# A change to a kernel

A Trainium2 kernel in Tile for eight cores. Each change is traced through the code before it is run; then its result is given, and at the end why.

## The inputs

From the reference program:

~~~python
kernel_name = 'mk_prb_d1_jaxref_r4_21e582'
~~~

The reference program's inputs, by name, type and shape, before any split over the cores:

~~~text
L0_attn_x: bfloat16 [4, 1024, 256]
L0_attn_Wq: bfloat16 [256, 256]
L0_attn_bq: bfloat16 [256]
L0_attn_Wk: bfloat16 [256, 256]
L0_attn_bk: bfloat16 [256]
L0_attn_Wv: bfloat16 [256, 256]
L0_attn_bv: bfloat16 [256]
L0_attn_Wo: bfloat16 [256, 256]
L0_attn_bo: bfloat16 [256]
L0_ffn_Wr: bfloat16 [256, 8]
L0_ffn_W1: bfloat16 [8, 256, 1024]
L0_ffn_b1: bfloat16 [8, 1024]
L0_ffn_W2: bfloat16 [8, 1024, 256]
L0_ffn_b2: bfloat16 [8, 256]
~~~

## The kernel

This version passes the check below. Parts that the changes do not touch are left out, as marked.

~~~python
import numpy as np
import ml_dtypes
from contextlib import ExitStack
from concourse import mybir
import concourse.bass as bass
F32 = mybir.dt.float32
BF = mybir.dt.bfloat16
I32 = mybir.dt.int32
U32 = mybir.dt.uint32
ACT = mybir.ActivationFunctionType
ALU = mybir.AluOpType
AX = mybir.AxisListType
ET = mybir.EngineType
GROUPS = [list(range(8))]
ALL8 = ("core_a", "core_b", "hbm")
GELU_AT = 40
BOUND = (70.0 * 16.0) ** 2
def input_shard_spec():
    return {
        "L0_ffn_W1": (ALL8, None, None),
        "L0_ffn_b1": (ALL8, None),
        "L0_ffn_W2": (ALL8, None, None),
        "L0_ffn_b2": (ALL8, None),
    }
def _constants():
    b = ml_dtypes.bfloat16
    p = np.arange(128)
    ident = np.eye(128)
    upper = (p[:, None] < p[None, :]).astype(np.float32)
    iota = np.broadcast_to(p[None, :], (128, 128))
    perm = np.zeros((2, 128, 128))
# ... lines 32 to 39 left out
    cb = np.concatenate([ident, upper, iota, perm[0], perm[1], blk, col, row], axis=1)
    cf = np.zeros((128, 96), np.float32)
# ... lines 42 to 60 left out
    rope = np.tile(rope, (8, 1, 1))
    return cb.astype(b), cf, rope.astype(b)
def kernel(tc, ins, outs):
    nc = tc.nc
    V, S, P, T, D = nc.vector, nc.scalar, nc.gpsimd, nc.tensor, nc.sync
    x_all = ins["L0_attn_x"][:, :, :].flatten_outer_dims()
# ... lines 67 to 72 left out
    NOSYNC = mybir.DependencyInfo(mybir.DependencyClass.NoSync, mybir.DependencyReason.DATA)
    with ExitStack() as es:
        sb = es.enter_context(tc.sbuf_pool(name="sb", bufs=1))
        wk = es.enter_context(tc.sbuf_pool(name="wk", bufs=3))
        nmp = es.enter_context(tc.sbuf_pool(name="nm", bufs=1))
        pp = es.enter_context(tc.sbuf_pool(name="pp", bufs=8))
        dr = es.enter_context(tc.tile_pool(name="dr", bufs=1, space=bass.MemoryType.DRAM))
        psS = es.enter_context(tc.psum_pool(name="psS", bufs=2))
        psA = es.enter_context(tc.psum_pool(name="psA", bufs=1))
        psM = es.enter_context(tc.psum_pool(name="psM", bufs=2))
        psC = es.enter_context(tc.psum_pool(name="psC", bufs=1))
        x8 = sb.tile([128, 8, 256], BF, name="x8")
        cb = sb.tile([128, 768], BF, name="cb")
        ident, upper, iota = cb[:, 0:128], cb[:, 128:256], cb[:, 256:384]
        perm = [cb[:, 384:512], cb[:, 512:640]]
        blk = cb[:, 640:672]
        wr = sb.tile([128, 2, 8], BF, name="wr")
        W = {nm: sb.tile([128, 2, 256], BF, name="w_" + nm) for nm in ("Wq", "Wk", "Wv")}
        WS = {nm: sb.tile([128, 2, 256], BF, name="ws_" + nm) for nm in ("Wq", "Wk")}
        brow = sb.tile([3, 256], BF, name="brow")
        brs = sb.tile([3, 256], BF, name="brs")
        rope = sb.tile([128, 2, 1024], BF, name="rope")
        cf = sb.tile([128, 96], F32, name="cf")
        bos = sb.tile([1, 2, 256], BF, name="bos")
        wo = sb.tile([128, 2, 256], BF, name="wo")
        w1 = sb.tile([128, 2, 1024], BF, name="w1")
        w2 = sb.tile([128, 8, 256], BF, name="w2")
        b1h = sb.tile([128, 8], BF, name="b1h")
        mhalf = sb.tile([128, 4], F32, name="mhalf")
        ones = sb.tile([128, 128], BF, name="ones")
        mv = sb.tile([128, 8, 2], F32, name="mv")
        rstd = sb.tile([128, 8], F32, name="rstd")
        nmr = sb.tile([128, 8], F32, name="nmr")
        xn = sb.tile([128, 8, 256], BF, name="xn")
        xnT = sb.tile([128, 2, 1024], BF, name="xnT")
        xT = sb.tile([128, 2, 512], BF, name="xT")
        warm = sb.tile([128, 2], F32, name="warm")
        bc = sb.tile([128, 2, 6], F32, name="bc")
        bvs = sb.tile([128, 2], BF, name="bvs")
        a2a_i = sb.tile([128, 8, 12], F32, name="a2a_i")
        a2a_o = sb.tile([128, 8, 12], F32, name="a2a_o")
        pay = sb.tile([128, 32, 7], BF, name="pay")
        one64 = sb.tile([128, 64], F32, name="one64")
        vv = sb.tile([128, 8, 16, 32], BF, name="vv")
        dense = dr.tile([4096, 256], BF, name="dense")
        z = sb.tile([128, 2048], BF, name="z")
        mxc = sb.tile([128, 2], F32, name="mxc")
        def wload(eng, tile, nm):
            eng.dma_start(out=tile[:], in_=ins[nm][:, :].rearrange("(c p) n -> p c n", p=128))
        def swap_pairs(copy, dst, src):
            a = src.rearrange("p (n two) -> p n two", two=2)
            o = dst.rearrange("p (n two) -> p n two", two=2)
            for i in range(2):
                copy(o[:, :, i], a[:, :, 1 - i])
        def flat(t):
            return t[:].rearrange("p c n -> p (c n)")
        def bn(t):
            st = wk.tile([128, 6], F32, name="st")
            V.bn_stats(st[:], x8[:, t, :])
            return st
        def aggr(t, st):
            V.bn_aggr(mv[:, t, :], st[:])
        def inv_std(hh):
            ve = wk.tile([128, 4], F32, name="ve")
            sl = slice(4 * hh, 4 * hh + 4)
            V.tensor_scalar(ve[:], mv[:, sl, 1], 1e-5, None, op0=ALU.add)
            P.tensor_tensor(rstd[:, sl], ve[:], mhalf[:], op=ALU.pow)
        def stats(hh):
            ts = range(4 * hh, 4 * hh + 4)
            prev = None
            for t in ts:
                st = bn(t)
                if prev is not None:
                    aggr(t - 1, prev)
                prev = st
            aggr(4 * hh + 3, prev)
            inv_std(hh)
        def neg_mean(hh, eng):
            sl = slice(4 * hh, 4 * hh + 4)
            if eng is V:
                V.scalar_tensor_tensor(nmr[:, sl], in0=mv[:, sl, 0], scalar=-1.0, in1=rstd[:, sl], op0=ALU.mult, op1=ALU.mult)
            else:
                P.tensor_tensor(nmr[:, sl], mv[:, sl, 0], rstd[:, sl], op=ALU.mult)
                P.tensor_scalar(nmr[:, sl], nmr[:, sl], -1.0, None, op0=ALU.mult)
        def xnorm(t, eng):
            eng.tensor_scalar(xn[:, t, :], x8[:, t, :], rstd[:, t:t + 1], nmr[:, t:t + 1], op0=ALU.mult, op1=ALU.add)
        def transposes(pool, tag, src, t0, copies):
            pt = pool.tile([128, 2, 512], BF, name=tag)
            for t in range(4):
                for c in range(2):
                    T.transpose(pt[:, c, 128 * t:128 * t + 128], src[:, t0 + t, 128 * c:128 * c + 128], ident)
            for c, copy in enumerate(copies):
                copy(c, pt)
        order = es.enter_context(ExitStack())
        order.enter_context(tc.manual_schedule(engines={ET.DVE, ET.Pool, ET.Activation, ET.SP}))
        if True:
# ... lines 169 to 172 left out
            wload(S, W["Wk"], "L0_attn_Wk")
            for i, nm in enumerate(("bq", "bk", "bv")):
                D.dma_start(out=brow[i:i + 1, :], in_=ins["L0_attn_" + nm][:].rearrange("(o n) -> o n", o=1))
            V.memset(warm[:], 0.0)
            P.memset(mhalf[:], -0.5)
            P.memset(ones[:], 1.0)
            P.memset(mxc[:], 0.0)
            P.memset(one64[:], 1.0)
            S.activation(warm[:, 0:1], warm[:, 1:2], ACT.Exp)
            D.dma_start(out=rope[:], in_=rope_d[:, :, bass.ds(half * 512, 1024)])
            D.dma_start(out=cf[:], in_=cf_d[:, :])
            D.dma_start(out=x8[:, 4:8, :], in_=x_all[bass.ds((pid // 2) * 1024 + (1 - half) * 512, 512), :].rearrange("(t p) d -> p t d", p=128))
            wload(D, W["Wv"], "L0_attn_Wv")
            D.dma_start(out=b1h[:], in_=ins["L0_ffn_b1"][0, :].rearrange("(p c) -> p c", p=128))
            D.dma_start(out=bos[:, 0, :], in_=ins["L0_attn_bo"][:].rearrange("(o n) -> o n", o=1))
            D.dma_start(out=bos[:, 1, :], in_=ins["L0_ffn_b2"][:, :])
            wload(D, wo, "L0_attn_Wo")
            D.dma_start(out=w1[:], in_=ins["L0_ffn_W1"][0, :, :].rearrange("(c p) n -> p c n", p=128))
            D.dma_start(out=w2[:], in_=ins["L0_ffn_W2"][0, :, :].rearrange("(p c) n -> p c n", p=128))
# ... lines 192 to 195 left out
            lg = psC.tile([128, 5, 8], F32, name="c")
# ... lines 197 to 201 left out
            bps = psM.tile([128, 2, 6], F32, name="m")
# ... lines 203 to 207 left out
            csum = wk.tile([128, 1, 8], F32, name="csum")
            lo = sb.tile([128, 4, 8], F32, name="lo")
            mx = wk.tile([128, 4], F32, name="mx")
            sm = wk.tile([128, 4], F32, name="sm")
            rc = wk.tile([128, 4], F32, name="rc")
            ex = sb.tile([128, 4, 8], F32, name="ex")
# ... lines 214 to 232 left out
            transposes(psS, "s", xn, 0, [lambda c, pt: S.copy(xnT[:, 0, 0:512], pt[:, 0, :]), lambda c, pt: V.tensor_copy(xnT[:, 1, 0:512], pt[:, 1, :])])
            with tc.collective(replica_groups=GROUPS, shared_outs=[a2a_o[:]], sems=1) as cc:
                (r,) = cc.sems
                inc = cc.remote_dma_broadcast_einops(a2a_o[:], a2a_i[:], remote_sem=r, rearrange="R p S f -> S p R f")
                cc.wait_inc(r, inc, acquire=[a2a_o[:]])
            stats(1)
            neg_mean(1, P)
            for t in range(4, 8):
                xnorm(t, P)
            P.memset(vv[:, :, :, 16:32], 1.0)
            P.memset(z[:], 0.0)
            for i in range(4):
                D.dma_start(out=dense[:].rearrange("(p q) d -> p (q d)", p=128)[:, i * 2048:(i + 1) * 2048], in_=z[:])
        NS = [4, 2, 4, 2]
        kg = [sb.tile([128, 1024], BF, name="kg%d" % g) for g in range(4)]
        qs = [sb.tile([128, NS[g], 512], BF, name="qs%d" % g) for g in range(4)]
        qf = [sb.tile([128, 512], BF, name="qf%d" % t) for t in range(2)]
        kf = [sb.tile([128, 1024], BF, name="kf%d" % t) for t in range(2)]
        tt = {}
        def proj(nm, t, sl, pool, act=False):
            n = sl.stop - sl.start
            if pool is psS:
                pab = psS.tile([128, 2, 512], F32, name="s")
                pa, pb = pab[:, 0, 0:n], pab[:, 1, 0:n]
            elif n == 256:
                pab = psM.tile([128, 2, 256], F32, name="m")
                pa, pb = pab[:, 0, :], pab[:, 1, :]
            else:
                pa = psM.tile([128, 512], F32, name="m")[:]
                pb = psM.tile([128, 512], F32, name="m")[:]
            for wt, ps in ((W["W" + nm], pa), (WS["W" + nm], pb)):
                for c in range(2):
                    T.matmul(ps, lhsT=wt[:, c, 128 * t:128 * t + 128], rhs=xnT[:, c, sl], start=(c == 0), stop=(c == 1))
            t1 = wk.tile([128, 512], BF, name="t1")[:, 0:n]
            t2 = wk.tile([128, 512], BF, name="t2")[:, 0:n]
            i = "qkv".index(nm)
            tt[nm] = (t1, t2)
            for k, (ps, to) in enumerate(((pa, t1), (pb, t2))):
                bias = bc[:, t, 3 * k + i:3 * k + i + 1]
                if act:
                    S.activation(to, ps, ACT.Identity, bias=bias)
                    V.tensor_tensor(to, to, rope[:, k, sl], op=ALU.mult)
                else:
                    V.scalar_tensor_tensor(to, in0=ps, scalar=bias, in1=rope[:, k, sl], op0=ALU.add, op1=ALU.mult)
                yield
        def kproj(t, hh, pool, eng, act=False):
            sl = slice(512 * hh, 512 * hh + 512)
            yield from proj("k", t, sl, pool, act)
            t1, t2 = tt["k"]
            eng.tensor_tensor(kf[t][:, sl], t1, t2, op=ALU.add)
            if eng is V:
                yield
            for a in range(2):
                eng.tensor_scalar(kg[2 * t + a][:, sl], kf[t][:, sl], cf[:, a:a + 1], cf[:, 2 + a:3 + a], op0=ALU.mult, op1=ALU.add)
                if eng is V:
                    yield
        def qproj(t, qb, pool):
            sl = slice(256 * qb, 256 * qb + 256)
            yield from proj("q", t, sl, pool)
            t1, t2 = tt["q"]
            V.tensor_tensor(qf[t][:, sl], t1, t2, op=ALU.add)
            yield
            n = 0
            for a in range(2):
                g = 2 * t + a
                for s in range(NS[g]):
                    c = (8 + 4 * a + s) if NS[g] == 4 else (4 + 2 * a + s)
                    V.tensor_scalar(qs[g][:, s, sl], qf[t][:, sl], cf[:, c:c + 1], None, op0=ALU.mult)
                    n += 1
                    if n % 2 == 0:
                        yield
        def vproj(k2):
            ps = psM.tile([128, 2, 256], F32, name="m")
            for i in range(2):
                for c in range(2):
                    T.matmul(ps[:, i, :], lhsT=xnT[:, c, 128 * (2 * k2 + i):128 * (2 * k2 + i) + 128], rhs=W["Wv"][:, c, :], start=(c == 0), stop=(c == 1))
            V.tensor_copy(vv[:, 2 * k2:2 * k2 + 2, :, 0:16], ps[:].rearrange("p k (h i) -> p k h i", h=16))
            yield
        def other_half():
            transposes(psM, "m", xn, 4, [lambda c, pt: S.copy(xnT[:, :, 512:1024], pt[:])])
            return iter(())
        def chain(*makers):
            for m in makers:
                yield from m()
        filler = chain(
            lambda: vproj(0), lambda: vproj(1), lambda: kproj(0, 1, psM, P), lambda: vproj(2), lambda: vproj(3),
            lambda: qproj(1, 0, psM), lambda: kproj(1, 0, psM, P), lambda: kproj(1, 1, psM, P),
            lambda: qproj(0, 1, psM), lambda: qproj(1, 1, psM))
        def fill(n=1):
            for _ in range(n):
                next(filler, None)
        def run(g):
            for _ in g:
                pass
        run(kproj(0, 0, psS, V, act=True))
        run(qproj(0, 0, psS))
        other_half()
        sc = sb.tile([128, 8, 4], F32, name="sc")
        V.tensor_copy(sc[:], a2a_o[:, :, 0:4])
        scv = sc[:].rearrange("p r t -> p (r t)")
        hi_i = sb.tile([128, 32], I32, name="hi_i")
        lo_i = sb.tile([128, 32], I32, name="lo_i")
        V.tensor_single_scalar(hi_i[:], scv.bitcast(I32), 15, op=ALU.logical_shift_right)
        V.tensor_single_scalar(lo_i[:], scv.bitcast(I32), 32767, op=ALU.bitwise_and)
        key1 = sb.tile([128, 32], F32, name="key1")
        V.tensor_copy(key1[:], hi_i[:])
        key2 = sb.tile([128, 32], F32, name="key2")
        V.tensor_copy(key2[:], lo_i[:])
        b732 = [128, 7, 32]
        def search(key, name):
            thr = sb.tile([128, 1], F32, name=name)
            V.memset(thr[:], 0.0)
            for k in range(5):
                st = cf[:, 16 + 7 * k:23 + 7 * k]
                ge = wk.tile(b732, BF, name="ge")
                V.scalar_tensor_tensor(ge[:], in0=key[:].unsqueeze(1).to_broadcast(b732), scalar=thr[:], in1=st.unsqueeze(2).to_broadcast(b732), op0=ALU.subtract, op1=ALU.is_ge)
                cnt = wk.tile([128, 7], BF, name="cnt")
                with nc.allow_low_precision("counts up to 32 are exact in bf16"):
                    V.tensor_reduce(cnt[:], ge[:], axis=AX.X, op=ALU.add)
                tot = psC.tile([128, 7], F32, name="c")
                T.matmul(tot[:], lhsT=ones[:], rhs=cnt[:], start=True, stop=True)
                fill()
                junk = wk.tile([128, 7], F32, name="junk")
                n = wk.tile([128, 1], F32, name="n")
                V.tensor_scalar(junk[:], tot[:], 1023.5, None, op0=ALU.is_ge, op1=ALU.add, accum_out=n[:])
                V.scalar_tensor_tensor(thr[:], in0=n[:], scalar=float(2 ** (12 - 3 * k)), in1=thr[:], op0=ALU.mult, op1=ALU.add)
            return thr
        h_t = search(key1, "h_t")
        dlt = sb.tile([128, 32], F32, name="dlt")
        V.tensor_scalar(dlt[:], key1[:], h_t[:], 1.0, op0=ALU.subtract, op1=ALU.min)
        V.tensor_scalar(dlt[:], dlt[:], -1.0, 32768.0, op0=ALU.max, op1=ALU.mult)
        V.tensor_tensor(key2[:], key2[:], dlt[:], op=ALU.add)
        l_t = search(key2, "l_t")
        ind = sb.tile([128, 2, 32], BF, name="ind")
        V.tensor_scalar(ind[:, 0, :], key2[:], l_t[:], None, op0=ALU.is_gt)
        V.tensor_scalar(ind[:, 1, :], key2[:], l_t[:], None, op0=ALU.is_equal)
        indf = ind[:].rearrange("p a c -> p (a c)")
        pf = psC.tile([128, 2, 64], F32, name="c")
        T.matmul(pf[:, 0, :], lhsT=upper, rhs=indf, start=True, stop=True)
        T.matmul(pf[:, 1, :], lhsT=ones[:], rhs=indf, start=True, stop=True)
        cs = sb.tile([128, 64], F32, name="cs")
        fill()
        V.tensor_tensor_scan(cs[:], one64[:], pf[:, 1, :], initial=0.0, op0=ALU.mult, op1=ALU.add)
        V.tensor_tensor(cs[:], cs[:], pf[:, 1, :], op=ALU.subtract)
        V.tensor_tensor(cs[:], cs[:], pf[:, 0, :], op=ALU.add)
        V.scalar_tensor_tensor(cs[:], in0=cs[:], scalar=-4096.0, in1=indf, op0=ALU.add, op1=ALU.mult)
        posi = sb.tile([128, 32], I32, name="posi")
        V.scalar_tensor_tensor(posi[:], in0=cs[:, 0:32], scalar=4096.0, in1=cs[:, 32:64], op0=ALU.add, op1=ALU.add)
        pl_i = sb.tile([128, 2, 32], I32, name="pl_i")
        V.tensor_single_scalar(pl_i[:, 0, :], posi[:], 127, op=ALU.bitwise_and)
        V.tensor_single_scalar(pl_i[:, 1, :], posi[:], 7, op=ALU.logical_shift_right)
        fill()
        plf = sb.tile([128, 2, 32], BF, name="plf")
        V.tensor_copy(plf[:], pl_i[:])
        pay3 = pay[:].rearrange("p (r t) k -> p r t k", r=8)
        P.tensor_copy(pay[:, :, 0], cb[:, 704:736])
        P.tensor_copy(pay[:, :, 1], cb[:, 672:704])
        P.tensor_copy(pay3[:, :, :, 2], a2a_o[:, :, 0:4])
        for k in range(2):
            src = a2a_o[:, :, 4 + 4 * k:8 + 4 * k]
            P.tensor_copy(pay3[:, :, :, 3 + 2 * k], src)
            P.tensor_tensor(pay3[:, :, :, 4 + 2 * k], src, pay3[:, :, :, 3 + 2 * k], op=ALU.subtract)
        ohh = sb.tile([128, 32, 8], BF, name="ohh")
        V.tensor_tensor(ohh[:], plf[:, 1, :].unsqueeze(2).to_broadcast([128, 32, 8]), iota[:, 0:8].unsqueeze(1).to_broadcast([128, 32, 8]), op=ALU.is_equal)
        rhs = sb.tile([128, 32, 7, 8], BF, name="rhs")
        idp = psC.tile([128, 56], F32, name="c")
        for q in range(4):
            cs8 = slice(8 * q, 8 * q + 8)
            b88 = [128, 8, 7, 8]
            V.tensor_tensor(rhs[:, cs8], pay[:, cs8].unsqueeze(3).to_broadcast(b88), ohh[:, cs8].unsqueeze(2).to_broadcast(b88), op=ALU.mult)
            oh = wk.tile([128, 8, 128], BF, name="oh")
            b8 = [128, 8, 128]
            V.tensor_tensor(oh[:], plf[:, 0, cs8].unsqueeze(2).to_broadcast(b8), iota.unsqueeze(1).to_broadcast(b8), op=ALU.is_equal)
            for i in range(8):
                c = 8 * q + i
                T.matmul(idp[:], lhsT=oh[:, i, :], rhs=rhs[:, c, :, :].rearrange("p k h -> p (k h)"), start=(c == 0), stop=(c == 31))
        ids = sb.tile([128, 7, 8], F32, name="ids")
        V.tensor_copy(ids[:], idp[:].rearrange("p (k h) -> p k h", k=7))
        tok = sb.tile([128, 8], U32, name="tok")
        V.scalar_tensor_tensor(tok[:], in0=ids[:, 1, :], scalar=128.0, in1=ids[:, 0, :], op0=ALU.mult, op1=ALU.add)
        gat = ids[:, 2, :]
        rn = sb.tile([128, 2, 8], F32, name="rn")
        V.tensor_tensor(rn[:], ids[:, 3:7:2, :], ids[:, 4:7:2, :], op=ALU.add)
        run(filler)
        P.tensor_copy(bvs[:], bc[:, :, 2])
        nk = psM.tile([128, 512], F32, name="m")
        nq = psM.tile([64, 512], F32, name="m")
        for t in range(2):
            for hh in range(2):
                sq = wk.tile([128, 512], BF, name="sq")
                P.tensor_tensor(sq[:], kf[t][:, 512 * hh:512 * hh + 512], kf[t][:, 512 * hh:512 * hh + 512], op=ALU.mult)
                o = 64 * t + 32 * hh
                T.matmul(nk[o:o + 32, :], lhsT=blk, rhs=sq[:], start=True, stop=True)
            sq = wk.tile([128, 512], BF, name="sq")
# ... lines 427 to 430 left out
        mxb = sb.tile([128, 2], BF, name="mxb")
        V.tensor_scalar(mxb[:], mxc[:], 1e18, None, op0=ALU.min)
        mt = psM.tile([1, 2, 128], F32, name="m")
        for i in range(2):
            T.matmul(mt[:, i, :], lhsT=mxb[:, i:i + 1], rhs=ident, start=True, stop=True)
        m2 = sb.tile([1, 2], F32, name="m2")
        V.tensor_reduce(m2[:], mt[:], axis=AX.X, op=ALU.max)
        flag = sb.tile([1, 1], I32, name="flag")
        V.tensor_scalar(flag[:], m2[:, 0:1], m2[:, 1:2], BOUND, op0=ALU.mult, op1=ALU.is_gt)
        fl = nc.values_load(flag[0:1, 0:1], engines=[ET.PE, ET.Activation, ET.DVE], min_val=0, max_val=1)
        oT = [[sb.tile([128, 2, 256], BF, name="oT%d%d" % (qb, t)) for t in range(2)] for qb in range(2)]
        shuf = [16 + i % 16 for i in range(32)]
        state = {"last": None, "acc": None, "pend": []}
        def scores(qb, g, kc):
            s = psS.tile([128, 4, 256], F32, name="s")
            for b in range(2):
                lo_, hi_ = (0, 128) if NS[g] == 4 else (64 * b, 64 * b + 64)
                sl = slice(2 * b, 2 * b + 2) if NS[g] == 4 else slice(0, 2)
                T.matmul(s[:, 2 * b:2 * b + 2, :], lhsT=kg[g][lo_:hi_, 128 * kc:128 * kc + 128], rhs=qs[g][lo_:hi_, sl, 256 * qb:256 * qb + 256], start=True, stop=True)
            p = pp.tile([128, 4, 256], BF, name="p")
            state["last"] = S.activation(p[:], s[:], ACT.Exp, scale=0.0625)
            state["pend"].append((qb, g, kc, p))
        def pv():
            qb, g, kc, p = state["pend"].pop(0)
            t, a = g // 2, g % 2
            if a == 0 and kc == 0:
                state["acc"] = psA.tile([128, 2, 256], F32, name="acc")
            acc = state["acc"]
            for j in range(4):
                i = T.matmul(acc[32 * j:32 * j + 32, a, :], lhsT=vv[:, kc, 8 * t + 2 * j + a, :], rhs=p[:, j, :], start=(a == 0 and kc == 0), stop=(kc == 7), skip_group_check=True)
                if kc == 0 and a == 0:
                    state[j] = i
                if kc == 0 and a == 1:
                    tc.add_manual_dep(i.ins, state[j].ins.name, NOSYNC, reason="the bank's first write clears its flags")
            if a == 1 and kc == 7:
                normalise(qb, t, acc)
        def normalise(qb, t, acc):
            accs = nmp.tile([128, 512], F32, name="accs")
            V.tensor_copy(accs[:], acc[:].rearrange("p a n -> p (a n)"))
            rs = nmp.tile([128, 512], F32, name="rs")
            V.stream_shuffle(rs[:], accs[:], mask=shuf)
            r32 = nmp.tile([128, 512], F32, name="r32")
            V.reciprocal(r32[:], rs[:])
            V.tensor_tensor(oT[qb][t][:].rearrange("p a n -> p (a n)"), accs[:], r32[:], op=ALU.mult)
        def attend(units, hook=None):
            for i, u in enumerate(units):
                scores(*u)
                if len(state["pend"]) >= 4:
                    pv()
                    pv()
                if hook is not None:
                    hook(i)
        def flush():
            while state["pend"]:
                pv()
        def units(qb):
            return [(qb, 2 * t + a, kc) for t in range(2) for kc in range(8) for a in range(2)]
        attend(units(0))
        flush()
        order.close()
        with tc.If(fl > 0):
            for g in range(4):
                a, ns = g % 2, NS[g]
                for qt in range(4):
                    mxr = wk.tile([128, 4], F32, name="mxr")
                    for j in range(4):
                        s = psS.tile([128, 1024], F32, name="s")
# ... lines 498 to 501 left out
                    neg = wk.tile([128, 4, 2], BF, name="neg")
                    V.tensor_scalar(neg[:, :, 0], mxr[:], -1.0, None, op0=ALU.mult)
                    V.scalar_tensor_tensor(neg[:, :, 1], in0=mxr[:], scalar=-1.0, in1=neg[:, :, 0], op0=ALU.mult, op1=ALU.subtract)
                    for s_ in range(ns):
                        pad = wk.tile([128, 4, 32], BF, name="pad")
# ... lines 507 to 509 left out
                        tr = psM.tile([128, 128], F32, name="m")
                        T.matmul(tr[:], lhsT=pad[:].rearrange("p j i -> p (j i)"), rhs=ident, start=True, stop=True)
                        sl = qs[g][:, s_, 128 * qt:128 * qt + 128]
                        V.tensor_tensor(sl, sl, tr[:], op=ALU.add)
            attend(units(0))
            flush()
        resid = sb.tile([128, 4, 256], F32, name="resid")
        cvec = sb.tile([128, 256], F32, name="cvec")
        cps = psM.tile([128, 256], F32, name="m")
        for c in range(2):
            T.matmul(cps[:], lhsT=bvs[:, c:c + 1].to_broadcast([128, 128]), rhs=wo[:, c, :], start=(c == 0), stop=False)
        T.matmul(cps[:], lhsT=ones[0:1, :], rhs=bos[:, 0, :], start=False, stop=True)
        V.tensor_copy(cvec[:], cps[:])
        for t in range(4):
            P.tensor_tensor(resid[:, t, :], cvec[:], x8[:, t, :], op=ALU.add)
        wog = sb.tile([128, 4, 256], BF, name="wog")
        for t in range(2):
            ps = psM.tile([128, 2, 256], F32, name="m")
            for a in range(2):
                T.matmul(ps[:, a, :], lhsT=perm[a], rhs=wo[:, t, :], start=True, stop=True)
            V.tensor_copy(wog[:, 2 * t:2 * t + 2, :], ps[:])
        xs = [sb.tile([128, 256], BF, name="xs%d" % s) for s in range(8)]
        XT = sb.tile([128, 2, 1024], BF, name="XT")
        for s in range(8):
            P.indirect_dma_start(out=xs[s][:], out_offset=None, in_=x_all, in_offset=bass.IndirectOffsetOnAxis(ap=tok[:, s:s + 1], axis=0))
        b1s = sb.tile([128, 8], F32, name="b1s")
        V.tensor_copy(b1s[:], b1h[:])
        hT = sb.tile([128, 8, 1024], BF, name="hT")
        rsb = sb.tile([128, 8, 4, 256], BF, name="rsb")
        def prep(s):
            xg = wk.tile([128, 256], BF, name="xg")
            V.tensor_scalar(xg[:], xs[s][:], rn[:, 0, s:s + 1], rn[:, 1, s:s + 1], op0=ALU.mult, op1=ALU.add)
            pt = psM.tile([128, 2, 128], BF, name="m")
            for c in range(2):
                T.transpose(pt[:, c, :], xg[:, 128 * c:128 * c + 128], ident)
            V.tensor_copy(XT[:, :, 128 * s:128 * s + 128], pt[:])
        def ffn_up():
            prev = state["last"]
            for c in range(8):
                u = psS.tile([128, 1024], F32, name="s")
                for h in range(2):
                    for k in range(2):
                        T.matmul(u[:, 512 * h:512 * h + 512], lhsT=w1[:, k, c:1024:8], rhs=XT[:, k, 512 * h:512 * h + 512], start=(k == 0), stop=(k == 1))
                i = S.activation(hT[:, c, :], u[:], ACT.Gelu, bias=b1s[:, c:c + 1])
                tc.add_manual_dep(i.ins, prev.ins.name, NOSYNC, reason="table order")
                prev = i
            return prev
        scat = []
        def down(s):
            y = psM.tile([128, 256], F32, name="m")
            for c in range(8):
                T.matmul(y[:], lhsT=hT[:, c, 128 * s:128 * s + 128], rhs=w2[:, c, :], start=(c == 0), stop=False)
            T.matmul(y[:], lhsT=ones[0:1, :], rhs=bos[:, 1, :], start=False, stop=True)
            ys = sb.tile([128, 256], BF, name="ys%d" % s)
            V.tensor_scalar(ys[:], y[:], gat[:, s:s + 1], None, op0=ALU.mult)
            i = P.indirect_dma_start(out=dense[:], out_offset=bass.IndirectOffsetOnAxis(ap=tok[:, s:s + 1], axis=0), in_=ys[:], in_offset=None)
            for q in scat:
                tc.declare_no_dep(i.ins, q.ins, reason="slots hold distinct tokens")
            scat.append(i)
        def combine():
            with tc.collective(replica_groups=GROUPS, shared_outs=[rsb[:]], shared_ins=[dense[:]], sems=1) as cc:
                (r,) = cc.sems
                inc = cc.remote_dma_broadcast_einops(rsb[:], dense[:], remote_sem=r, rearrange="R (S t p) n -> S p R t n", sizes=dict(t=4, p=128))
                cc.wait_inc(r, inc, acquire=[rsb[:]])
        fps = {}
        def out_pre(qb):
            ps = psM.tile([128, 2, 256], F32, name="m")
            fps[qb] = ps
            for i in range(2):
                for r in range(8):
                    T.matmul(ps[:, i, :], lhsT=ident, rhs=rsb[:, r, 2 * qb + i, :], start=(i == 0 and r == 0), stop=False, skip_group_check=True)
        of = outs[0][:, :, :].flatten_outer_dims().rearrange("(r t p) d -> p r t d", r=8, t=4, p=128)
        def out_post(qb):
            ps = fps[qb]
            for t in range(2):
                for a in range(2):
                    for i in range(2):
                        T.matmul(ps[:, i, :], lhsT=oT[qb][t][:, a, 128 * i:128 * i + 128], rhs=wog[:, 2 * t + a, :], start=False, stop=(t == 1 and a == 1), skip_group_check=True)
            fin = sb.tile([128, 2, 256], BF, name="fin%d" % qb)
            V.tensor_tensor(fin[:], ps[:], resid[:, 2 * qb:2 * qb + 2, :], op=ALU.add)
            every = sb.tile([128, 8, 512], BF, name="every%d" % qb)
            with tc.collective(replica_groups=GROUPS, shared_outs=[every[:]], sems=1) as cc:
                (r,) = cc.sems
                inc = cc.remote_dma_broadcast_einops(every[:], fin[:].rearrange("p t d -> p (t d)"), remote_sem=r, repeat="R p f -> S p R f")
                cc.wait_inc(r, inc, acquire=[every[:]])
            for r in range(8):
                (D if r % 2 else S).dma_start(out=of[:, r, 2 * qb:2 * qb + 2], in_=every[:, r, :].rearrange("p (t d) -> p t d", t=2))
        for s in range(8):
            prep(s)
        def hook(i):
            n = 32 + i + 1
            if n == GELU_AT:
                state["glast"] = ffn_up()
            if n == GELU_AT + 1:
                tc.add_manual_dep(state["last"].ins, state["glast"].ins.name, NOSYNC, reason="table order")
            if GELU_AT < n <= GELU_AT + 8:
                down(n - GELU_AT - 1)
            if n == GELU_AT + 8:
                combine()
        attend(units(1), hook)
        out_pre(0)
        out_post(0)
        out_pre(1)
        flush()
        out_post(1)
~~~

## The check

Each version is built for the chip and then run in the instruction-level simulator with its race detector on. The run must end, and the outputs must be finite and agree with the reference within bounds. A version can fail by a data race, a semaphore race, a deadlock, NaN or inf, wrong values, a read of memory that it has not written, or a refusal by the build. The simulator fills memory that was never written with NaN and refuses most reads of bytes that still belong to an earlier tile. Tile gives a tile its slot at its first write; tiles of one tag take their slots in the order in which the code first writes them, while other ready work may be reordered; a deadlock over slots is found when the kernel is built.

## Change 1, to the kernel above

~~~diff
--- before.py
+++ after.py
@@ -1,3 +1,4 @@
+from collections import deque
 import numpy as np
 import ml_dtypes
 from contextlib import ExitStack
@@ -13,7 +14,7 @@
 ET = mybir.EngineType
 GROUPS = [list(range(8))]
 ALL8 = ("core_a", "core_b", "hbm")
-GELU_AT = 40
+N_A = 40
 BOUND = (70.0 * 16.0) ** 2
 def input_shard_spec():
     return {
@@ -178,6 +179,8 @@
             P.memset(ones[:], 1.0)
             P.memset(mxc[:], 0.0)
             P.memset(one64[:], 1.0)
+            P.memset(z[:], 0.0)
+            P.memset(vv[:, :, :, 16:32], 1.0)
             S.activation(warm[:, 0:1], warm[:, 1:2], ACT.Exp)
             D.dma_start(out=rope[:], in_=rope_d[:, :, bass.ds(half * 512, 1024)])
             D.dma_start(out=cf[:], in_=cf_d[:, :])
@@ -239,8 +242,6 @@
             neg_mean(1, P)
             for t in range(4, 8):
                 xnorm(t, P)
-            P.memset(vv[:, :, :, 16:32], 1.0)
-            P.memset(z[:], 0.0)
             for i in range(4):
                 D.dma_start(out=dense[:].rearrange("(p q) d -> p (q d)", p=128)[:, i * 2048:(i + 1) * 2048], in_=z[:])
         NS = [4, 2, 4, 2]
@@ -280,27 +281,18 @@
             yield from proj("k", t, sl, pool, act)
             t1, t2 = tt["k"]
             eng.tensor_tensor(kf[t][:, sl], t1, t2, op=ALU.add)
-            if eng is V:
-                yield
             for a in range(2):
                 eng.tensor_scalar(kg[2 * t + a][:, sl], kf[t][:, sl], cf[:, a:a + 1], cf[:, 2 + a:3 + a], op0=ALU.mult, op1=ALU.add)
-                if eng is V:
-                    yield
-        def qproj(t, qb, pool):
+        def qproj(t, qb, pool, eng):
             sl = slice(256 * qb, 256 * qb + 256)
             yield from proj("q", t, sl, pool)
             t1, t2 = tt["q"]
-            V.tensor_tensor(qf[t][:, sl], t1, t2, op=ALU.add)
-            yield
-            n = 0
+            eng.tensor_tensor(qf[t][:, sl], t1, t2, op=ALU.add)
             for a in range(2):
                 g = 2 * t + a
                 for s in range(NS[g]):
                     c = (8 + 4 * a + s) if NS[g] == 4 else (4 + 2 * a + s)
-                    V.tensor_scalar(qs[g][:, s, sl], qf[t][:, sl], cf[:, c:c + 1], None, op0=ALU.mult)
-                    n += 1
-                    if n % 2 == 0:
-                        yield
+                    eng.tensor_scalar(qs[g][:, s, sl], qf[t][:, sl], cf[:, c:c + 1], None, op0=ALU.mult)
         def vproj(k2):
             ps = psM.tile([128, 2, 256], F32, name="m")
             for i in range(2):
@@ -308,25 +300,97 @@
                     T.matmul(ps[:, i, :], lhsT=xnT[:, c, 128 * (2 * k2 + i):128 * (2 * k2 + i) + 128], rhs=W["Wv"][:, c, :], start=(c == 0), stop=(c == 1))
             V.tensor_copy(vv[:, 2 * k2:2 * k2 + 2, :, 0:16], ps[:].rearrange("p k (h i) -> p k h i", h=16))
             yield
-        def other_half():
-            transposes(psM, "m", xn, 4, [lambda c, pt: S.copy(xnT[:, :, 512:1024], pt[:])])
-            return iter(())
-        def chain(*makers):
-            for m in makers:
-                yield from m()
-        filler = chain(
-            lambda: vproj(0), lambda: vproj(1), lambda: kproj(0, 1, psM, P), lambda: vproj(2), lambda: vproj(3),
-            lambda: qproj(1, 0, psM), lambda: kproj(1, 0, psM, P), lambda: kproj(1, 1, psM, P),
-            lambda: qproj(0, 1, psM), lambda: qproj(1, 1, psM))
+        queue = deque()
         def fill(n=1):
-            for _ in range(n):
-                next(filler, None)
+            while n > 0 and queue:
+                if next(queue[0][1], queue) is queue:
+                    queue.popleft()
+                else:
+                    n -= 1
+        def ensure(*keys):
+            while any(k == key for k, _ in queue for key in keys):
+                fill()
         def run(g):
             for _ in g:
                 pass
+        oT = [[sb.tile([128, 2, 256], BF, name="oT%d%d" % (qb, t)) for t in range(2)] for qb in range(2)]
+        shuf = [16 + i % 16 for i in range(32)]
+        state = {"last": None, "acc": None, "n": 0}
+        pend = deque()
+        ALLU = [(0, 2 * t + a, kc) for t in range(2) for kc in range(8) for a in range(2)]
+        ALLU += [(1, a, kc) for kc in range(8) for a in range(2)]
+        ALLU += [(1, 2 + a, kc) for a in range(2) for kc in range(8)]
+        def scores(qb, g, kc):
+            ensure(("k", g // 2, kc // 4), ("q", g // 2, qb))
+            s = psS.tile([128, 4, 256], F32, name="s")
+            for b in range(2):
+                lo_, hi_ = (0, 128) if NS[g] == 4 else (64 * b, 64 * b + 64)
+                sl = slice(2 * b, 2 * b + 2) if NS[g] == 4 else slice(0, 2)
+                T.matmul(s[:, 2 * b:2 * b + 2, :], lhsT=kg[g][lo_:hi_, 128 * kc:128 * kc + 128], rhs=qs[g][lo_:hi_, sl, 256 * qb:256 * qb + 256], start=True, stop=True)
+            p = pp.tile([128, 4, 256], BF, name="p")
+            state["last"] = S.activation(p[:], s[:], ACT.Exp, scale=0.0625)
+            pend.append((qb, g, kc, p))
+        def pv(redo=False):
+            qb, g, kc, p = pend.popleft()
+            ensure(("v", kc // 2))
+            t, a = g // 2, g % 2
+            if a == 0 and kc == 0 and not redo:
+                state["acc"] = psA.tile([128, 2, 256], F32, name="acc")
+            acc = state["acc"]
+            for j in range(4):
+                i = T.matmul(acc[32 * j:32 * j + 32, a, :], lhsT=vv[:, kc, 8 * t + 2 * j + a, :], rhs=p[:, j, :], start=(a == 0 and kc == 0), stop=(kc == 7), skip_group_check=True)
+                if kc == 0 and a == 0:
+                    state[j] = i
+                if kc == 0 and a == 1:
+                    tc.add_manual_dep(i.ins, state[j].ins.name, NOSYNC, reason="the bank's first write clears its flags")
+            if kc == 7 and (qb, t) == (1, 1):
+                run(normalise(qb, t, acc, a, a + 1))
+            elif kc == 7 and a == 1:
+                g = normalise(qb, t, acc, 0, 2)
+                if redo or qb == 1:
+                    run(g)
+                else:
+                    queue.appendleft((("n", qb, t), g))
+        def normalise(qb, t, acc, a0, a1):
+            n = 256 * (a1 - a0)
+            accs = nmp.tile([128, 512], F32, name="accs")
+            rs = nmp.tile([128, 512], F32, name="rs")
+            r32 = nmp.tile([128, 512], F32, name="r32")
+            src = acc[:, a0:a1, :].rearrange("p a n -> p (a n)")
+            if n == 512:
+                V.tensor_copy(accs[:, 0:n], src)
+                src = accs[:, 0:n]
+                yield
+            V.stream_shuffle(rs[:, 0:n], src, mask=shuf)
+            yield
+            for c in range(0, n, 128):
+                V.reciprocal(r32[:, c:c + 128], rs[:, c:c + 128])
+                yield
+            V.tensor_tensor(oT[qb][t][:, a0:a1, :].rearrange("p a n -> p (a n)"), src, r32[:, 0:n], op=ALU.mult)
+            yield
+        def att(n=1, redo=False):
+            for _ in range(n):
+                if state["n"] == len(ALLU):
+                    return
+                scores(*ALLU[state["n"]])
+                state["n"] += 1
+                if len(pend) >= 4:
+                    pv(redo)
+                    pv(redo)
+        def flush(redo=False):
+            while pend:
+                pv(redo)
         run(kproj(0, 0, psS, V, act=True))
-        run(qproj(0, 0, psS))
-        other_half()
+        run(qproj(0, 0, psS, V))
+        att(1)
+        transposes(psM, "m", xn, 4, [lambda c, pt: S.copy(xnT[:, :, 512:1024], pt[:])])
+        att(1)
+        todo = (("v", 0), ("k", 0, 1), ("v", 1), ("v", 2), ("q", 1, 0), ("k", 1, 0), ("v", 3), ("k", 1, 1), ("q", 0, 1), ("q", 1, 1))
+        for key in todo:
+            if key[0] == "v":
+                queue.append((key, vproj(key[1])))
+            else:
+                queue.append((key, (kproj if key[0] == "k" else qproj)(key[1], key[2], psM, P)))
         sc = sb.tile([128, 8, 4], F32, name="sc")
         V.tensor_copy(sc[:], a2a_o[:, :, 0:4])
         scv = sc[:].rearrange("p r t -> p (r t)")
@@ -352,11 +416,20 @@
                 tot = psC.tile([128, 7], F32, name="c")
                 T.matmul(tot[:], lhsT=ones[:], rhs=cnt[:], start=True, stop=True)
                 fill()
+                att(2)
                 junk = wk.tile([128, 7], F32, name="junk")
                 n = wk.tile([128, 1], F32, name="n")
                 V.tensor_scalar(junk[:], tot[:], 1023.5, None, op0=ALU.is_ge, op1=ALU.add, accum_out=n[:])
                 V.scalar_tensor_tensor(thr[:], in0=n[:], scalar=float(2 ** (12 - 3 * k)), in1=thr[:], op0=ALU.mult, op1=ALU.add)
             return thr
+        pay3 = pay[:].rearrange("p (r t) k -> p r t k", r=8)
+        P.tensor_copy(pay[:, :, 0], cb[:, 704:736])
+        P.tensor_copy(pay[:, :, 1], cb[:, 672:704])
+        P.tensor_copy(pay3[:, :, :, 2], a2a_o[:, :, 0:4])
+        for k in range(2):
+            src = a2a_o[:, :, 4 + 4 * k:8 + 4 * k]
+            P.tensor_copy(pay3[:, :, :, 3 + 2 * k], src)
+            P.tensor_tensor(pay3[:, :, :, 4 + 2 * k], src, pay3[:, :, :, 3 + 2 * k], op=ALU.subtract)
         h_t = search(key1, "h_t")
         dlt = sb.tile([128, 32], F32, name="dlt")
         V.tensor_scalar(dlt[:], key1[:], h_t[:], 1.0, op0=ALU.subtract, op1=ALU.min)
@@ -372,6 +445,7 @@
         T.matmul(pf[:, 1, :], lhsT=ones[:], rhs=indf, start=True, stop=True)
         cs = sb.tile([128, 64], F32, name="cs")
         fill()
+        att(2)
         V.tensor_tensor_scan(cs[:], one64[:], pf[:, 1, :], initial=0.0, op0=ALU.mult, op1=ALU.add)
         V.tensor_tensor(cs[:], cs[:], pf[:, 1, :], op=ALU.subtract)
         V.tensor_tensor(cs[:], cs[:], pf[:, 0, :], op=ALU.add)
@@ -382,16 +456,9 @@
         V.tensor_single_scalar(pl_i[:, 0, :], posi[:], 127, op=ALU.bitwise_and)
         V.tensor_single_scalar(pl_i[:, 1, :], posi[:], 7, op=ALU.logical_shift_right)
         fill()
+        att(1)
         plf = sb.tile([128, 2, 32], BF, name="plf")
         V.tensor_copy(plf[:], pl_i[:])
-        pay3 = pay[:].rearrange("p (r t) k -> p r t k", r=8)
-        P.tensor_copy(pay[:, :, 0], cb[:, 704:736])
-        P.tensor_copy(pay[:, :, 1], cb[:, 672:704])
-        P.tensor_copy(pay3[:, :, :, 2], a2a_o[:, :, 0:4])
-        for k in range(2):
-            src = a2a_o[:, :, 4 + 4 * k:8 + 4 * k]
-            P.tensor_copy(pay3[:, :, :, 3 + 2 * k], src)
-            P.tensor_tensor(pay3[:, :, :, 4 + 2 * k], src, pay3[:, :, :, 3 + 2 * k], op=ALU.subtract)
         ohh = sb.tile([128, 32, 8], BF, name="ohh")
         V.tensor_tensor(ohh[:], plf[:, 1, :].unsqueeze(2).to_broadcast([128, 32, 8]), iota[:, 0:8].unsqueeze(1).to_broadcast([128, 32, 8]), op=ALU.is_equal)
         rhs = sb.tile([128, 32, 7, 8], BF, name="rhs")
@@ -403,6 +470,8 @@
             oh = wk.tile([128, 8, 128], BF, name="oh")
             b8 = [128, 8, 128]
             V.tensor_tensor(oh[:], plf[:, 0, cs8].unsqueeze(2).to_broadcast(b8), iota.unsqueeze(1).to_broadcast(b8), op=ALU.is_equal)
+            fill()
+            att(2)
             for i in range(8):
                 c = 8 * q + i
                 T.matmul(idp[:], lhsT=oh[:, i, :], rhs=rhs[:, c, :, :].rearrange("p k h -> p (k h)"), start=(c == 0), stop=(c == 31))
@@ -413,8 +482,12 @@
         gat = ids[:, 2, :]
         rn = sb.tile([128, 2, 8], F32, name="rn")
         V.tensor_tensor(rn[:], ids[:, 3:7:2, :], ids[:, 4:7:2, :], op=ALU.add)
-        run(filler)
-        P.tensor_copy(bvs[:], bc[:, :, 2])
+        xs = [sb.tile([128, 256], BF, name="xs%d" % s) for s in range(8)]
+        XT = sb.tile([128, 2, 1024], BF, name="XT")
+        for s in range(8):
+            P.indirect_dma_start(out=xs[s][:], out_offset=None, in_=x_all, in_offset=bass.IndirectOffsetOnAxis(ap=tok[:, s:s + 1], axis=0))
+        fill(2)
+        att(2)
         nk = psM.tile([128, 512], F32, name="m")
         nq = psM.tile([64, 512], F32, name="m")
         for t in range(2):
@@ -437,56 +510,30 @@
         V.tensor_reduce(m2[:], mt[:], axis=AX.X, op=ALU.max)
         flag = sb.tile([1, 1], I32, name="flag")
         V.tensor_scalar(flag[:], m2[:, 0:1], m2[:, 1:2], BOUND, op0=ALU.mult, op1=ALU.is_gt)
+        b1s = sb.tile([128, 8], F32, name="b1s")
+        V.tensor_copy(b1s[:], b1h[:])
+        hT = sb.tile([128, 8, 1024], BF, name="hT")
+        rsb = sb.tile([128, 8, 4, 256], BF, name="rsb")
+        def prep(s):
+            xg = wk.tile([128, 256], BF, name="xg")
+            V.tensor_scalar(xg[:], xs[s][:], rn[:, 0, s:s + 1], rn[:, 1, s:s + 1], op0=ALU.mult, op1=ALU.add)
+            pt = psM.tile([128, 2, 128], BF, name="m")
+            for c in range(2):
+                T.transpose(pt[:, c, :], xg[:, 128 * c:128 * c + 128], ident)
+            V.tensor_copy(XT[:, :, 128 * s:128 * s + 128], pt[:])
+        P.tensor_copy(bvs[:], bc[:, :, 2])
+        for s in range(8):
+            prep(s)
+            fill(2)
+            if state["n"] < N_A:
+                att(1)
+        while queue:
+            fill()
+        att(N_A - state["n"])
+        flush()
+        while queue:
+            fill()
         fl = nc.values_load(flag[0:1, 0:1], engines=[ET.PE, ET.Activation, ET.DVE], min_val=0, max_val=1)
-        oT = [[sb.tile([128, 2, 256], BF, name="oT%d%d" % (qb, t)) for t in range(2)] for qb in range(2)]
-        shuf = [16 + i % 16 for i in range(32)]
-        state = {"last": None, "acc": None, "pend": []}
-        def scores(qb, g, kc):
-            s = psS.tile([128, 4, 256], F32, name="s")
-            for b in range(2):
-                lo_, hi_ = (0, 128) if NS[g] == 4 else (64 * b, 64 * b + 64)
-                sl = slice(2 * b, 2 * b + 2) if NS[g] == 4 else slice(0, 2)
-                T.matmul(s[:, 2 * b:2 * b + 2, :], lhsT=kg[g][lo_:hi_, 128 * kc:128 * kc + 128], rhs=qs[g][lo_:hi_, sl, 256 * qb:256 * qb + 256], start=True, stop=True)
-            p = pp.tile([128, 4, 256], BF, name="p")
-            state["last"] = S.activation(p[:], s[:], ACT.Exp, scale=0.0625)
-            state["pend"].append((qb, g, kc, p))
-        def pv():
-            qb, g, kc, p = state["pend"].pop(0)
-            t, a = g // 2, g % 2
-            if a == 0 and kc == 0:
-                state["acc"] = psA.tile([128, 2, 256], F32, name="acc")
-            acc = state["acc"]
-            for j in range(4):
-                i = T.matmul(acc[32 * j:32 * j + 32, a, :], lhsT=vv[:, kc, 8 * t + 2 * j + a, :], rhs=p[:, j, :], start=(a == 0 and kc == 0), stop=(kc == 7), skip_group_check=True)
-                if kc == 0 and a == 0:
-                    state[j] = i
-                if kc == 0 and a == 1:
-                    tc.add_manual_dep(i.ins, state[j].ins.name, NOSYNC, reason="the bank's first write clears its flags")
-            if a == 1 and kc == 7:
-                normalise(qb, t, acc)
-        def normalise(qb, t, acc):
-            accs = nmp.tile([128, 512], F32, name="accs")
-            V.tensor_copy(accs[:], acc[:].rearrange("p a n -> p (a n)"))
-            rs = nmp.tile([128, 512], F32, name="rs")
-            V.stream_shuffle(rs[:], accs[:], mask=shuf)
-            r32 = nmp.tile([128, 512], F32, name="r32")
-            V.reciprocal(r32[:], rs[:])
-            V.tensor_tensor(oT[qb][t][:].rearrange("p a n -> p (a n)"), accs[:], r32[:], op=ALU.mult)
-        def attend(units, hook=None):
-            for i, u in enumerate(units):
-                scores(*u)
-                if len(state["pend"]) >= 4:
-                    pv()
-                    pv()
-                if hook is not None:
-                    hook(i)
-        def flush():
-            while state["pend"]:
-                pv()
-        def units(qb):
-            return [(qb, 2 * t + a, kc) for t in range(2) for kc in range(8) for a in range(2)]
-        attend(units(0))
-        flush()
         order.close()
         with tc.If(fl > 0):
             for g in range(4):
@@ -511,38 +558,25 @@
                         T.matmul(tr[:], lhsT=pad[:].rearrange("p j i -> p (j i)"), rhs=ident, start=True, stop=True)
                         sl = qs[g][:, s_, 128 * qt:128 * qt + 128]
                         V.tensor_tensor(sl, sl, tr[:], op=ALU.add)
-            attend(units(0))
-            flush()
+            state["n"] = 0
+            att(N_A, redo=True)
+            flush(redo=True)
         resid = sb.tile([128, 4, 256], F32, name="resid")
         cvec = sb.tile([128, 256], F32, name="cvec")
-        cps = psM.tile([128, 256], F32, name="m")
-        for c in range(2):
-            T.matmul(cps[:], lhsT=bvs[:, c:c + 1].to_broadcast([128, 128]), rhs=wo[:, c, :], start=(c == 0), stop=False)
-        T.matmul(cps[:], lhsT=ones[0:1, :], rhs=bos[:, 0, :], start=False, stop=True)
-        V.tensor_copy(cvec[:], cps[:])
-        for t in range(4):
-            P.tensor_tensor(resid[:, t, :], cvec[:], x8[:, t, :], op=ALU.add)
         wog = sb.tile([128, 4, 256], BF, name="wog")
-        for t in range(2):
-            ps = psM.tile([128, 2, 256], F32, name="m")
-            for a in range(2):
-                T.matmul(ps[:, a, :], lhsT=perm[a], rhs=wo[:, t, :], start=True, stop=True)
-            V.tensor_copy(wog[:, 2 * t:2 * t + 2, :], ps[:])
-        xs = [sb.tile([128, 256], BF, name="xs%d" % s) for s in range(8)]
-        XT = sb.tile([128, 2, 1024], BF, name="XT")
-        for s in range(8):
-            P.indirect_dma_start(out=xs[s][:], out_offset=None, in_=x_all, in_offset=bass.IndirectOffsetOnAxis(ap=tok[:, s:s + 1], axis=0))
-        b1s = sb.tile([128, 8], F32, name="b1s")
-        V.tensor_copy(b1s[:], b1h[:])
-        hT = sb.tile([128, 8, 1024], BF, name="hT")
-        rsb = sb.tile([128, 8, 4, 256], BF, name="rsb")
-        def prep(s):
-            xg = wk.tile([128, 256], BF, name="xg")
-            V.tensor_scalar(xg[:], xs[s][:], rn[:, 0, s:s + 1], rn[:, 1, s:s + 1], op0=ALU.mult, op1=ALU.add)
-            pt = psM.tile([128, 2, 128], BF, name="m")
+        def residual():
+            cps = psM.tile([128, 256], F32, name="m")
             for c in range(2):
-                T.transpose(pt[:, c, :], xg[:, 128 * c:128 * c + 128], ident)
-            V.tensor_copy(XT[:, :, 128 * s:128 * s + 128], pt[:])
+                T.matmul(cps[:], lhsT=bvs[:, c:c + 1].to_broadcast([128, 128]), rhs=wo[:, c, :], start=(c == 0), stop=False)
+            T.matmul(cps[:], lhsT=ones[0:1, :], rhs=bos[:, 0, :], start=False, stop=True)
+            V.tensor_copy(cvec[:], cps[:])
+            for t in range(4):
+                P.tensor_tensor(resid[:, t, :], cvec[:], x8[:, t, :], op=ALU.add)
+            for t in range(2):
+                ps = psM.tile([128, 2, 256], F32, name="m")
+                for a in range(2):
+                    T.matmul(ps[:, a, :], lhsT=perm[a], rhs=wo[:, t, :], start=True, stop=True)
+                V.tensor_copy(wog[:, 2 * t:2 * t + 2, :], ps[:])
         def ffn_up():
             prev = state["last"]
             for c in range(8):
@@ -594,19 +628,25 @@
                 cc.wait_inc(r, inc, acquire=[every[:]])
             for r in range(8):
                 (D if r % 2 else S).dma_start(out=of[:, r, 2 * qb:2 * qb + 2], in_=every[:, r, :].rearrange("p (t d) -> p t d", t=2))
+        state["glast"] = ffn_up()
+        def unit():
+            first = state["n"] == N_A
+            scores(*ALLU[state["n"]])
+            state["n"] += 1
+            if first:
+                tc.add_manual_dep(state["last"].ins, state["glast"].ins.name, NOSYNC, reason="table order")
+            if len(pend) >= 4:
+                pv()
+                pv()
         for s in range(8):
-            prep(s)
-        def hook(i):
-            n = 32 + i + 1
-            if n == GELU_AT:
-                state["glast"] = ffn_up()
-            if n == GELU_AT + 1:
-                tc.add_manual_dep(state["last"].ins, state["glast"].ins.name, NOSYNC, reason="table order")
-            if GELU_AT < n <= GELU_AT + 8:
-                down(n - GELU_AT - 1)
-            if n == GELU_AT + 8:
-                combine()
-        attend(units(1), hook)
+            unit()
+            down(s)
+        combine()
+        unit()
+        unit()
+        residual()
+        while state["n"] < len(ALLU):
+            unit()
         out_pre(0)
         out_post(0)
         out_pre(1)
~~~

### Trace

1. Hunks in order.
- `deque` import; `GELU_AT` becomes `N_A`.
- Memsets of `z` and `vv[..16:32]` move to the start of the Pool stream.
- `kproj` loses yields; `qproj` takes an engine.
- `filler` becomes `queue` with `fill`/`ensure`. `scores`, `pv` and `normalise` move up; `normalise` becomes a generator (tags accs, rs, r32; PSUM tag acc). `ALLU` reorders the units.
- `att` calls go into the search, scan and one-hot stretches. `pay` writes move before the first search.
- Gathers, `XT`, `prep` move before the flag load. `run(filler)` goes.
- `values_load` moves after 40 units; the If redoes 40.
- `residual()` wraps the bias and `wog` work; `ffn_up` runs right after the If.

2. Memsets. `z` is read by the later `D.dma_start(out=dense...)`; `vproj` writes only `0:16` of `vv`. Tile tracks the `z` pair; the two writes of `vv` share no columns. Closed.

3. Are `kf` and `qf` complete when `nk` reads them, now that `run(filler)` is gone? `fill` counts yields: vproj 1, kproj 2, qproj 2, `normalise` with n=512 gives 7 (copy, shuffle, four reciprocals, multiply). `todo` totals 16: v0 is 1, k01 2-3, v1 4, v2 5, q10 6-7, k10 8-9, v3 10, k11 11-12, q01 13-14, q11 15-16. An item leaves only when a later `next` returns the sentinel.

4. First search, starting with two units issued.
- k=0: fill gives 1; at n=4 `pv` of units 0,1 ensures v0, giving 2.
- k=1: 3. k=2: 4, then v1 ensured for kc=2, giving 5. k=3: 6. Units 8,9 (kc=4) find k01 gone. k=4: 7, n=12.
Second search.
- k=0: 8. k=1: 9; kc=6 ensures v3 with two fills, 11; n=16.
- k=2: 12; units 16,17 need k10 and q10, both gone; `pv` of 14,15 puts normalise(0,0) at the front; n=18.
- k=3 and k=4: normalise yields 1 and 2; n=22.

5. Continuing: the fill before the scan gives normalise 3, n=24; the next fill gives 4; `att(1)` issues unit 24 (kc=4, t=1), whose ensure of k11 runs 5, 6, 7, then finishes k11 and takes q01 to 13; n=25. The four one-hot trips fill to 14, 15, 16 and then exhaust q11. The queue is empty at n=33, so `fill(2)` does nothing. `att(2)` reaches n=35, n=34 queuing only normalise(0,1). All `kf` and `qf` writes precede `nk` and `nq`, so they are not read unwritten.

6. Could a half-issued projection hold a psM slot while `nk` and `nq` take both? By step 5 no projection is live there. Earlier, between two yields of `proj`, intervening code uses psC and psS only. In the prep loop the queue holds only `normalise`, which takes no psM tile.

7. psA has one buffer. Is an accumulator's copy issued before its successor's first write? normalise(0,0) is queued at n=18; the next trip's `fill()` issues `V.tensor_copy(accs...)`; the new acc starts at n=20. normalise(0,1) is queued at n=34; `prep(0)` and `fill(2)` issue its copy and shuffle before n=36 starts (1,0). The old bank is released by a DVE instruction already ahead, so no slot cycle arises. The nm tiles are used one generator at a time: normalise(0,0) is exhausted before normalise(0,1) begins.

8. The prep loop: n goes 36, 37, 38, 39, 40 for s=0..4, then stays. `att(0)` does nothing, `flush` pops 38,39. pend peaks at 4 against eight p slots.

9. If body: `state["n"] = 0`, 40 units again. `not redo` keeps `state["acc"]` at the (1,0) tile, so no tile is taken in the branch that must outlive it. Each a=0, kc=0 has `start=True`, and the Trainium skill (PSUM) states that this clears the bank's bits over the quadrants written; a=1, kc=0 then overwrites, ordered by the manual dependency. The redo passes t=0, t=1 of qb 0, normalising each by `run(g)`, and ends with (1,0) kc 0..3 in acc, exactly what the untaken path leaves. All `qs` columns were shifted, so kc 4..7 outside use the same queries. Closed.

10. After the If: units 40..47 with `down(0..7)`, then `combine`. Pairs pop at even n; 46,47 pop at n=50 and normalise at once; unit 48 starts a new acc at n=52. For (1,1), a=0 runs kc 0..7 as units 48..55, then a=1. At unit 55 only half 0 is normalised. Its reads of the bank against the a=1 matmuls are a PE and DVE pair on one bank, which Tile's dependency tracking serialises. Half 1 was untouched since the clear, so its kc=0 overwrites.

11. Operand legality in the n=256 form: `stream_shuffle` reads fp32 PSUM, allowed for VectorE; the multiply has one PSUM tensor (`src`) and one SBUF tensor (`r32`), within the one-PSUM-input limit the Trainium skill (PSUM) gives. `accs` is then never written, so it takes no slot and is never read. `rs[:, 0:n]` is written before `reciprocal`, in four 128-column... for n=256, two pieces; each is written before the multiply.

12. `qproj` on Pool: operands `t1`, `t2`, `qf`, `cf` are all SBUF; the [P,1] scalar form is already `kproj`'s on Pool. `bc` in PSUM is not involved: the PSUM reads in `proj` stay on V or S.

13. Moved names: `pay` before `search` reads `cb` and `a2a_o`, which the collective acquires earlier. Gathers follow `tok`; `prep` follows `xs` and `rn`. In Pool order the gathers wait for `tok`, whose DVE and PE producers need `pay` and one-hots issued earlier; no cycle. `resid` and `wog` are written in `residual()` before `out_post(0)`. `bvs` is written before it. Tiles in `sb` are moved, not added, so there is no meaningful growth.

14. `ffn_up` takes `prev = state["last"]`, now the last Exp traced inside the If, and adds a NoSync edge to it. Does that cross a block harmfully? The If is scheduled as a unit ahead of the Gelu, so the edge points backwards and demands nothing new. Whether the builder objects to a name from inside the block is not shown by the printed lines. The edge from the first later Exp to `glast` is within one block.

15. Lines 427 to 430 and `_constants` are left out; the printed inputs they need are complete by step 5. The riskiest new access is `nk`/`nq` reading `kf` and `qf` without `run(filler)`; the ensure for k11 and the fourth one-hot `fill()` close it. The only residue is the edge of step 14. The forecast is a pass.

Verdict before the run: it passes the check (chance of passing: 77 in 100).

### Result

The version passed the check.

## Why change 1 passed

A near version read memory that it had not written, or went out of bounds:

~~~text
concourse.bass_interp.WorkerFailure: Worker process crashed during simulation: 1 (exit code 1), 2 (exit code 1), 3 (exit code 1), 4 (exit code 1), 5 (exit code 1), 6 (exit code 1), 7 (exit code 1), 8 (exit code 1)
Worker 1 raised RuntimeError: Attempt to read data for sbuf tensor vv_154 (id: 38) accessed memory that's partially uninitialized
(The other workers' errors are in this exception's `raised`, and on stderr.)
~~~

From that version to this one:

~~~diff
--- before.py
+++ after.py
@@ -304,8 +304,11 @@
         def fill(n=1):
             while n > 0 and queue:
-                if next(queue[0], queue) is queue:
+                if next(queue[0][1], queue) is queue:
                     queue.popleft()
                 else:
                     n -= 1
+        def ensure(*keys):
+            while any(k == key for k, _ in queue for key in keys):
+                fill()
         def run(g):
             for _ in g:
@@ -319,4 +322,5 @@
         ALLU += [(1, 2 + a, kc) for a in range(2) for kc in range(8)]
         def scores(qb, g, kc):
+            ensure(("k", g // 2, kc // 4), ("q", g // 2, qb))
             s = psS.tile([128, 4, 256], F32, name="s")
             for b in range(2):
@@ -329,4 +333,5 @@
         def pv(redo=False):
             qb, g, kc, p = pend.popleft()
+            ensure(("v", kc // 2))
             t, a = g // 2, g % 2
             if a == 0 and kc == 0 and not redo:
@@ -346,5 +351,5 @@
                     run(g)
                 else:
-                    queue.appendleft(g)
+                    queue.appendleft((("n", qb, t), g))
         def normalise(qb, t, acc, a0, a1):
             n = 256 * (a1 - a0)
@@ -381,6 +386,10 @@
         transposes(psM, "m", xn, 4, [lambda c, pt: S.copy(xnT[:, :, 512:1024], pt[:])])
         att(1)
-        queue.extend([vproj(0), kproj(0, 1, psM, P), vproj(1), vproj(2), qproj(1, 0, psM, P), kproj(1, 0, psM, P), vproj(3),
-                      kproj(1, 1, psM, P), qproj(0, 1, psM, P), qproj(1, 1, psM, P)])
+        todo = (("v", 0), ("k", 0, 1), ("v", 1), ("v", 2), ("q", 1, 0), ("k", 1, 0), ("v", 3), ("k", 1, 1), ("q", 0, 1), ("q", 1, 1))
+        for key in todo:
+            if key[0] == "v":
+                queue.append((key, vproj(key[1])))
+            else:
+                queue.append((key, (kproj if key[0] == "k" else qproj)(key[1], key[2], psM, P)))
         sc = sb.tile([128, 8, 4], F32, name="sc")
         V.tensor_copy(sc[:], a2a_o[:, :, 0:4])
~~~

The change lets attention units be traced while projections are still queued. The weakest place is therefore `pv`, whose matmul reads `vv[:, kc, ...]`, columns 0:16 of which only `vproj` writes. Tile follows tracing order, so a read traced before its writer gets no wait on that writer (rule from the code and message).

`ensure(("v", kc // 2))` keeps it right. In the first search at k=2, n reaches 8 and units 4 and 5 (kc=2) are popped. By then that trip's `fill()` has traced `vproj(1)`, because at n=4 the ensure for `("v", 0)` had already drawn the first yield of `kproj(0, 1)`. The ensure for `("v", 1)` finds the key still queued and drains the spent item, then draws `vproj(2)`.

The near version lacked that line, and its queue began `vproj(0), kproj(0, 1, psM, P), vproj(1)`. Three fills at k=0, 1, 2 give `vproj(0)` and the two yields of `kproj`. `vproj(1)` is not traced when kc=2 is read. Columns 16:32 hold the memset's ones, which fits "partially uninitialized" for `vv_154`. The message does not name the matmul, so kc=2 is likely its first.

By the same count at least three more reads would come too early there (not run): kc=6 needs `vproj(3)`, unit 16 needs `kg[2]`, and unit 24 needs the second half of `kg[2]`, which `kproj(1, 1)` writes. `ensure(("v", kc // 2))` and `ensure(("k", g // 2, kc // 4), ("q", g // 2, qb))` cover them.

On a chip. No chip run of this version is shown, and a pass in the simulator leaves that open.

The trace in hindsight. The forecast was right. Step 4 decided it: its counts of v1 ensured at 5 and v3 at 11 recount correctly. Step 15 nevertheless ranked `nk`/`nq` as riskiest, while the near version failed on `vv`.

Step 6, "intervening code uses psC and psS only", is false: `att` also calls `pv`, which takes psA's `acc`. At n=4 that happens with `kproj(0, 1)` at its first yield. No psM tile is taken, so the closure stands.

Step 12, "`bc` in PSUM", is false: `bc = sb.tile([128, 2, 6], F32, name="bc")` is in SBUF.

The result settles step 14's doubt: the build accepted the edge to the Exp inside the If. Whether the run took that branch is not shown.

To carry over. When a change issues consumers between steps of lazily traced producers, count by hand, for every tile read, whether its writer has been traced before the first read. Where it has not, a forced drain keyed to that writer, ahead of the read, cures it.
